# A change to a kernel

A Trainium2 kernel in raw Bass. Each change is traced through the code before it is run; then its result is given, and at the end why.

## The inputs

The reference program's inputs, by name, type and shape:

~~~text
L0_attn_a_x: float32 [4, 1024, 128]
L0_attn_a_Wk: float32 [128, 128]
L0_attn_a_Wq: float32 [128, 128]
L0_attn_a_Wv: float32 [128, 128]
L0_attn_a_Wo: float32 [128, 128]
L0_attn_a_bo: float32 [128]
L0_attn_a_kln_w: float32 [8]
L0_attn_a_kln_b: float32 [8]
L0_attn_a_qln_w: float32 [8]
L0_attn_a_qln_b: float32 [8]
L0_attn_b_ternary_factor_u: float32 [1024, 128]
L0_attn_b_ternary_factor_v: float32 [1024, 128]
L0_ffn_ln1_g: float32 [128]
L0_ffn_ln1_b: float32 [128]
L0_ffn_attn_w: float32 [128, 128]
L0_ffn_ln2_g: float32 [128]
L0_ffn_ln2_b: float32 [128]
L0_ffn_gate_w: float32 [8, 128]
L0_ffn_gate_proj: float32 [8, 512, 128]
L0_ffn_up_proj: float32 [8, 512, 128]
L0_ffn_down_proj: float32 [8, 128, 512]
~~~

## The kernel

This version passes the check below. Parts that the changes do not touch are left out, as marked.

~~~python
from contextlib import ExitStack
import concourse.bass as bass
from concourse import mybir
F32 = mybir.dt.float32
F32R = mybir.dt.float32r
BF16 = mybir.dt.bfloat16
U32 = mybir.dt.uint32
ALU = mybir.AluOpType
ACT = mybir.ActivationFunctionType
AX = mybir.AxisListType
P = 128
BATCH, SEQ, DIM = 4, 1024, 128
TILES = SEQ // P
ALL = BATCH * TILES
HALF = 512
EPS = 1e-5
HEADS, HD = 16, 8
GROUP = 4
GROUPS = HEADS // GROUP
STACK = P // GROUP
MASKED = -1e30
CH, RANK = 16, 64
MSG_SCALE = 0.03125
EXPERTS, INTER = 8, 512
BLOCKS = INTER // P
UNITS = EXPERTS * BLOCKS
GTOK = 4
def ds(start, size):
    return bass.DynSlice(start, size)
class Link:
    def __init__(self, eng, sem, base=0):
        self.eng, self.sem, self.base, self.n = eng, sem, base, 0
    def __call__(self, ins):
        self.n += 1
        ins.then_inc(self.sem, 1)
# ... lines 36 to 49 left out
def setup_phase(nc, d, k):
    with ExitStack() as ctx:
        def sb(name, shape, dt=F32):
            return ctx.enter_context(nc.sbuf_tensor(name, shape, dt))
        def sem(name):
            return ctx.enter_context(nc.semaphore(name))
# ... lines 56 to 84 left out
        def _(act):
            act.wait_ge(small_full, 1)
            act.copy(k["attn_wT"][:, :], small_turned[:, 0:DIM])
            act.copy(k["gate_wT"][:, :], small_turned[:, DIM:DIM + EXPERTS]).then_inc(copied, 1)
# ... lines 89 to 116 left out
def factors_phase(nc, d, k):
    with ExitStack() as ctx:
        def sem(name):
            return ctx.enter_context(nc.semaphore(name))
        turn = [ctx.enter_context(nc.psum_tensor(f"turn{i}", [P, HALF], F32)) for i in range(CH // 4)]
# ... lines 122 to 128 left out
        def _(act):
            act.dma_start(uv[RANK:P], d["v"].rearrange("(c r) z -> r c z", r=RANK)).then_inc(uv_in, 16)
            for i in range(1, CH // 4, 2):
                act.wait_ge(turn_full, i + 1)
                act.copy(k["uvT"][:, i * HALF:(i + 1) * HALF], turn[i][:, :])
        @block.vector
        def _(dve):
            dve.wait_ge(uv_in, 32)
            dve.tensor_scalar(k["uv"][:, :], k["uv"][:, :], MSG_SCALE, None, ALU.mult).then_inc(uv_scaled, 1)
            for i in range(0, CH // 4, 2):
                dve.wait_ge(turn_full, i + 1)
                dve.tensor_copy(k["uvT"][:, i * HALF:(i + 1) * HALF], turn[i][:, :])
        @block.tensor
        def _(pe):
            pe.wait_ge(uv_scaled, 1)
            for i in range(CH // 4):
                for j in range(4):
                    c = 4 * i + j
                    mm = pe.transpose(turn[i][:, j * P:(j + 1) * P], k["uv"][:, c * DIM:(c + 1) * DIM], k["ident"][:, :])
                mm.then_inc(turn_full, 1)
def attention_phase(nc, k):
    STEPS_BATCH = GROUPS * TILES
    SCORE_UNITS = GROUPS * 22
    MAX_UNITS = 43
    UNITS_AHEAD = 2 + TILES + 4 + MAX_UNITS + 2
    UNITS_BATCH = 2 + TILES + GROUPS * (4 + MAX_UNITS + 2 + 2) + 4
    LINKS_AHEAD = MOMENT_LINKS + 2 + 23 + 2
    LINKS = MOMENT_LINKS + 2 + 23 + GROUPS * (2 + 2) + 2
    with ExitStack() as ctx:
        def sb(name, shape, dt=F32):
            return ctx.enter_context(nc.sbuf_tensor(name, shape, dt))
        def sem(name):
            return ctx.enter_context(nc.semaphore(name))
# ... lines 162 to 164 left out
        zT = sb("a_zT", [P, SEQ])
        qk = sb("a_qk", [P, TILES, 2, HEADS, HD])
        prob = [sb(f"a_prob{i}", [P, GROUP, SEQ]) for i in range(2)]
        qk_sum, qk_var, qk_dev, qk_rstd = (sb(n, [P, TILES * 2 * HEADS]) for n in ("a_qk_sum", "a_qk_var", "a_qk_dev", "a_qk_rstd"))
        v_next = sb("a_v_next", [P, TILES, HEADS, HD])
        v1 = sb("a_v1", [P, TILES, HEADS, STACK])
        q_st = sb("a_q_st", [P, TILES, HEADS, STACK])
        k_st = sb("a_k_st", [P, TILES, HEADS, STACK])
        qT = [sb(f"a_qT{i}", [P, SEQ], F32R) for i in range(2)]
        qmT = [sb(f"a_qmT{i}", [P, SEQ], F32R) for i in range(2)]
        kT = [sb(f"a_kT{i}", [P, GROUP, SEQ], F32R) for i in range(2)]
        maxima = sb("a_maxima", [P, TILES, GROUP, 2])
        oT = sb("a_oT", [P, SEQ])
        o_den = [sb(f"a_o_den{i}", [P, 4, GROUP]) for i in range(2)]
        o_tok = sb("a_o_tok", [P, TILES, HEADS, HD])
        o_tokT = sb("a_o_tokT", [P, SEQ])
        qk_sq = o_tokT[:, :].rearrange("p (t h s) -> p t h s", h=HEADS, s=HD)
        proj = [sb(f"a_proj{i}", [P, 4, DIM]) for i in range(2)]
        score = [ctx.enter_context(nc.psum_tensor(f"a_score{i}", [P, SEQ], F32)) for i in range(2)]
        o_acc = ctx.enter_context(nc.psum_tensor("a_o_acc", [P, SEQ], F32))
        unit = [ctx.enter_context(nc.psum_tensor(f"a_unit{i}", [P, HALF], F32)) for i in range(2)]
        cleared, link_sem, var_ready, dev_ready, z_ready, stack_ready, shift_ready = (
            sem(n) for n in ("a_cleared", "a_link", "a_var_ready", "a_dev_ready", "a_z_ready", "a_stack_ready", "a_shift_ready"))
        v_ready = sem("a_v_ready")
        unit_full, score_full, o_free, kT_cleared = (sem(n) for n in ("a_unit_full", "a_score_full", "a_o_free", "a_kT_cleared"))
        unit_free = [sem(f"a_unit_free{i}") for i in range(2)]
        prob_ready = [sem(f"a_prob_ready{i}") for i in range(2)]
        pv_done = [sem(f"a_pv_done{i}") for i in range(2)]
        block = ctx.enter_context(nc.Block())
        def max_units():
            for qt in range(TILES):
                w = (qt + 1) * P
                if w <= HALF:
                    per = min(GROUP, HALF // w) if w != 384 else 1
                    for h in range(0, GROUP, per):
                        yield qt, range(h, h + per), 0, w, True, 0
                else:
                    for h in range(GROUP):
                        yield qt, range(h, h + 1), 0, HALF, False, 0
                        yield qt, range(h, h + 1), HALF, w - HALF, True, 1
        MAXES = list(max_units())
        assert len(MAXES) == MAX_UNITS
# ... lines 207 to 216 stand in the diff
        class Units:
            def __init__(self, b, ahead):
                self.b, self.n = b, ahead - 1
            def next(self):
                self.n += 1
                return unit[self.n % 2]
            def wait_empty(self, eng):
                eng.wait_ge(unit_free[self.n % 2], self.b * (UNITS_BATCH // 2) + self.n // 2 + 1)
            def wait_full(self, eng):
                eng.wait_ge(unit_full, self.b * UNITS_BATCH + self.n + 1)
            def wait_emptied(self, eng, n):
                eng.wait_ge(unit_free[n % 2], self.b * (UNITS_BATCH // 2) + n // 2 + 2)
            def free(self):
                return unit_free[self.n % 2]
        @block.tensor
        def _(pe):
            pe.wait_ge(cleared, 5)
            scores_done = []
            for g in range(GROUPS):
                for j in range(TILES):
                    scores_done.append((scores_done or [0])[-1] + len(score_units(j)[0]))
            def program(b, u, ahead, last):
                scores_made = [0]
                def turn(srcs):
                    out = u.next()
                    u.wait_empty(pe)
                    for i, s in enumerate(srcs):
                        mm = pe.transpose(out[:, i * P:(i + 1) * P], s, k["ident"][:, :])
                    mm.then_inc(unit_full, 1)
# ... lines 246 to 254 stand in the diff
                    pe.matmul(out[:, 0:3 * DIM], zT[:, t * P:(t + 1) * P], k["w_qkv"][:, :], start=True, stop=True)\
                      .then_inc(unit_full, 1)
                def maxima_unit(g, n):
                    qt, heads, first, width, masked, _ = MAXES[n]
                    out = u.next()
                    u.wait_empty(pe)
                    for i, h in enumerate(heads):
                        o = out[:, i * width:(i + 1) * width]
                        mm = pe.matmul(o, qT[g % 2][:, qt * P:(qt + 1) * P], kT[g % 2][:, h, first:first + width],
                                       start=True, stop=not masked)
                        if masked:
                            mm = pe.matmul(o[:, width - P:width], k["ident16"][:, :], k["mask"][:, :],
                                           start=False, stop=True)
                    mm.then_inc(unit_full, 1)
                def turn_shifted(g):
                    pe.wait_ge(shift_ready, b * GROUPS + g + 1)
                    return [turn([heads_of(q_st, g % GROUPS, t) for t in range(4 * i, 4 * i + 4)]) for i in range(2)]
                def scores(g, j, beside):
                    groups, width = score_units(j)
                    lo = j * P
                    base = SEQ - width
                    for heads in groups:
                        s = scores_made[0]
                        scores_made[0] += 1
                        out = score[s % 2]
                        pe.wait_ge(prob_ready[s % 2], b * (SCORE_UNITS // 2) + s // 2 + 1)
                        for i, h in enumerate(heads):
                            at = i * width - base
                            lhs = kT[g % 2][:, h, lo:lo + P]
                            first = True
                            for q0, q1 in ((lo, max(lo, HALF)), (max(lo, HALF), SEQ)):
                                if q0 == q1:
                                    continue
                                mm = pe.matmul(out[:, at + q0:at + q1], lhs, qmT[g % 2][:, q0:q1], start=True, stop=not first)
# ... lines 289 to 293 left out
                        beside()
                def weigh(g, j, beside):
                    step = g * TILES + j
                    if j == 0:
                        pe.wait_ge(o_free, b * GROUPS + g + 1)
                        if g == 0:
                            pe.wait_ge(v_ready, b + 1)
                    done = scores_done[step]
                    for i in range(2):
                        pe.wait_ge(prob_ready[i], b * (SCORE_UNITS // 2) + (done + 1 - i) // 2 + 1)
                    lo = j * P
                    for q0, q1 in ((lo, max(lo, HALF)), (max(lo, HALF), SEQ)):
                        if q0 == q1:
                            continue
                        for h in range(GROUP):
                            mm = pe.matmul(o_acc[h * STACK:(h + 1) * STACK, q0:q1], v1[:, j, g * GROUP + h, :],
                                           prob[step % 2][:, h, q0:q1], start=(j == 0),
                                           stop=(j == (3 if q1 == HALF else TILES - 1)))
                        if q1 == HALF:
                            beside()
                    mm.then_inc(pv_done[step % 2], 1)
                def turn_out(g):
                    pe.wait_ge(o_free, b * GROUPS + g + 2)
                    for i in range(2):
                        out = u.next()
                        u.wait_empty(pe)
                        for t in range(4):
                            mm = pe.transpose(out[:, t * P:(t + 1) * P], oT[:, (4 * i + t) * P:(4 * i + t + 1) * P], k["ident"][:, :])
                        mm.then_inc(unit_full, 1)
                    return u.n
                if ahead:
                    pe.wait_ge(z_ready, 1)
                    for i in range(2):
                        turn([z[:, t, :] for t in range(4 * i, 4 * i + 4)])
                    for n in (u.n - 1, u.n):
                        u.wait_emptied(pe, n)
# ... lines 330 to 336 stand in the diff
                    for n in turn_shifted(0):
                        u.wait_emptied(pe, n)
                    return
                shifted = stacks = []
                for g in range(GROUPS):
                    follows = g + 1 < GROUPS or not last
                    for j in range(TILES):
                        todo = list(max_slice(g, j)) if follows else []
                        places = len(score_units(j)[0]) + (2 if 1 <= j <= 4 else 1)
                        share = -(-len(todo) // places)
                        def beside(count=share):
                            for n in todo[:count]:
                                maxima_unit(g + 1, n)
                            del todo[:count]
# ... lines 351 to 380 stand in the diff
                out_units = [turn([o_tok[:, t, :, :].rearrange("p h s -> p (h s)") for t in range(4 * i, 4 * i + 4)])
                             for i in range(2)]
                for i in range(2):
                    u.wait_emptied(pe, out_units[i])
                    out = u.next()
                    u.wait_empty(pe)
                    for t in range(4):
                        mm = pe.matmul(out[:, t * P:(t + 1) * P], o_tokT[:, (4 * i + t) * P:(4 * i + t + 1) * P],
                                       k["w_o"][:, :], start=True, stop=True)
                    mm.then_inc(unit_full, 1)
                assert last or u.n + 1 == UNITS_AHEAD + UNITS_BATCH, (u.n + 1, UNITS_AHEAD + UNITS_BATCH)
            program(0, Units(0, 0), True, False)
            with pe.Fori(0, BATCH - 1) as b:
                program(b, Units(b, UNITS_AHEAD), False, False)
            program(BATCH - 1, Units(BATCH - 1, UNITS_AHEAD), False, True)
        @block.scalar
        def _(act):
            act.wait_ge(kT_cleared, 1)
            def program(b, u, ahead, last):
                nb = 0 if ahead else b + 1
                def token_dev():
                    act.wait_ge(var_ready, 2 * nb + 1)
                    act.activation(dev[:, :], spread[:, :], ACT.Sqrt).then_inc(dev_ready, 1)
                def head_dev():
                    act.wait_ge(var_ready, 2 * nb + 2)
                    act.activation(qk_dev[:, :], qk_var[:, :], ACT.Sqrt).then_inc(dev_ready, 1)
                def projected(t):
                    src = u.next()
                    u.wait_full(act)
                    act.copy(qk[:, t, :, :, :].rearrange("p a h s -> p (a h s)"), src[:, 0:2 * DIM])
                    act.copy(v_next[:, t, :, :], src[:, 2 * DIM:3 * DIM].rearrange("p (h s) -> p h s", s=HD))\
                       .then_inc(u.free(), 1)
                def values():
# ... lines 414 to 428 stand in the diff
                    for t in range(TILES):
                        projected(t)
# ... lines 431 to 437 stand in the diff
                    act.wait_ge(pv_done[1], b * (STEPS_BATCH // 2) + (g + 1) * TILES // 2 + 1)
                    act.copy(oT[:, :], o_acc[:, :]).then_inc(o_free, 1)
                for g in range(GROUPS):
                    follows = g + 1 < GROUPS or not last
                    for j in range(TILES):
                        step = g * TILES + j
                        groups, width = score_units(j)
                        lo, base = j * P, SEQ - width
                        act.wait_ge(pv_done[step % 2], b * (STEPS_BATCH // 2) + step // 2 + 1)
                        for heads in groups:
                            act.wait_ge(score_full, b * SCORE_UNITS + s + 1)
                            src = score[s % 2][:, :].rearrange("p (h q) -> p h q", q=width)
# ... lines 450 to 461 stand in the diff
                            if (g, j) == (0, TILES - 1):
                                u.n += 2
                            if g == 1:
                                projected(j)
# ... lines 466 to 477 stand in the diff
                for i in range(2):
                    src = u.next()
                    u.wait_full(act)
                    act.copy(o_tokT[:, i * HALF:(i + 1) * HALF], src[:, :]).then_inc(u.free(), 1)
                u.n += 2
                assert s == SCORE_UNITS and (last or u.n + 1 == UNITS_AHEAD + UNITS_BATCH)
            program(0, Units(0, 0), True, False)
            with act.Fori(0, BATCH - 1) as b:
                program(b, Units(b, UNITS_AHEAD), False, False)
            program(BATCH - 1, Units(BATCH - 1, UNITS_AHEAD), False, True)
        @block.gpsimd
        def _(pool):
            start_free(pool, *unit_free, *prob_ready, *pv_done, o_free)
            pool.memset(k_st[:, :, :, :], 0.0).then_inc(cleared, 1)
            pool.wait_ge(cleared, 1)
            pool.memset(k_st[:, :, :, 3 * HD:3 * HD + 2], 1.0).then_inc(cleared, 1)
            pool.memset(v1[:, :, :, HD + 1:STACK], 0.0).then_inc(cleared, 1)
            pool.memset(v1[:, :, :, HD:HD + 1], 1.0).then_inc(cleared, 1)
            pool.memset(q_st[:, :, :, :], 0.0).then_inc(cleared, 1)
        @block.vector
        def _(dve):
            for i in range(2):
                ins = dve.memset(kT[i][:, :, :].bitcast(F32), 0.0)
            ins.then_inc(kT_cleared, 1)
            dve.wait_ge(cleared, 5)
            def program(b, u, link, ahead, last):
# ... lines 504 to 506 left out
                def token_moments():
                    for t in range(TILES):
                        ins = dve.bn_stats(stats[:, t, :], x_tile(t))
                    link(ins)
                    row_moments(dve, link, stats, mean[:, :], spread[:, :], work[:, :], TILES).then_inc(var_ready, 1)
                def token_norm():
                    dve.wait_ge(dev_ready, 2 * nb + 1)
                    link(dve.reciprocal(rstd[:, :], dev[:, :]))
                    for t in range(TILES):
                        ins = dve.tensor_scalar(z[:, t, :], x_tile(t), mean[:, t:t + 1], rstd[:, t:t + 1], ALU.subtract, ALU.mult)
                    ins.then_inc(z_ready, 1)
                def token_turned():
                    for i in range(2):
                        src = u.next()
                        u.wait_full(dve)
                        dve.tensor_copy(zT[:, i * HALF:(i + 1) * HALF], src[:, :]).then_inc(u.free(), 1)
                ROWS = TILES * HEADS
                rows = [P, TILES, HEADS, HD]
                def per_head(stat, a):
                    return stat[:, a * ROWS:(a + 1) * ROWS].rearrange("p (t h) -> p t h", h=HEADS)
                def spread_over(stat, a):
                    return per_head(stat, a).unsqueeze(3).broadcast_to(rows)
                def head_moments(a):
                    one = qk[:, :, a, :, :]
                    link(dve.tensor_reduce(per_head(qk_sum, a), one, AX.X, ALU.add))
                    link(dve.tensor_scalar(per_head(qk_sum, a), per_head(qk_sum, a), 1.0 / HD, None, ALU.mult))
                    link(dve.tensor_tensor(one, one, spread_over(qk_sum, a), ALU.subtract))
                    link(dve.tensor_tensor(qk_sq[:, :, :, :], one, one, ALU.mult))
                    link(dve.tensor_reduce(per_head(qk_var, a), qk_sq[:, :, :, :], AX.X, ALU.add))
                def head_spread():
                    dve.tensor_scalar(qk_var[:, :], qk_var[:, :], 1.0 / HD, EPS, ALU.mult, ALU.add).then_inc(var_ready, 1)
                def head_rstd():
                    dve.wait_ge(dev_ready, 2 * nb + 2)
                    link(dve.reciprocal(qk_rstd[:, :], qk_dev[:, :]))
                def head_norm(a):
                    one = qk[:, :, a, :, :]
                    link(dve.tensor_tensor(one, one, spread_over(qk_rstd, a), ALU.mult))
                    for i, op in enumerate((ALU.mult, ALU.add)):
                        w = k["ln_rows"][:, (2 * a + i) * HD:(2 * a + i + 1) * HD]
                        link(dve.tensor_tensor(one, one, w.unsqueeze(1).unsqueeze(1).broadcast_to(rows), op))
                def stack_keys():
                    kk = qk[:, :, 1, :, :]
                    link(dve.tensor_copy(k_st[:, :, :, 0:HD].bitcast(F32R), kk))
                    link(dve.tensor_tensor(k_st[:, :, :, 2 * HD:3 * HD].bitcast(F32R), kk, k_st[:, :, :, 0:HD], ALU.subtract))
                    link(dve.tensor_copy(k_st[:, :, :, HD:2 * HD], k_st[:, :, :, 0:HD]))
                def stack_queries():
                    q = qk[:, :, 0, :, :]
                    link(dve.tensor_copy(q_st[:, :, :, 0:HD].bitcast(F32R), q))
# ... lines 555 to 565 stand in the diff
                    u.wait_full(dve)
                    dve.tensor_reduce(maxima[:, qt, heads[0]:heads[-1] + 1, part],
                                      src[:, 0:len(heads) * width].rearrange("p (h w) -> p h w", w=width),
                                      AX.X, ALU.max).then_inc(u.free(), 1)
                def shift(g):
                    u.wait_emptied(dve, u.n)
                    link(dve.tensor_tensor(maxima[:, 4:TILES, :, 0], maxima[:, 4:TILES, :, 0], maxima[:, 4:TILES, :, 1], ALU.max))
                    heads = slice(g % GROUPS * GROUP, (g % GROUPS + 1) * GROUP)
                    hi, lo = q_st[:, :, heads, 3 * HD], q_st[:, :, heads, 3 * HD + 1]
# ... lines 575 to 581 stand in the diff
                        u.wait_full(dve)
                        o = src[:, :].rearrange("p (t h s) -> p t h s", t=4, s=STACK)
                        link(dve.reciprocal(o_den[i][:, :, :], o[:, :, :, HD]))
                        ins = dve.tensor_tensor(o_tok[:, 4 * i:4 * i + 4, g * GROUP:(g + 1) * GROUP, :], o[:, :, :, 0:HD],
                                                o_den[i][:, :, :].unsqueeze(3).broadcast_to([P, 4, GROUP, HD]), ALU.mult)
                        ins.then_inc(u.free(), 1)
                if ahead:
                    token_moments()
                    token_norm()
                    token_turned()
                    u.n += TILES
                    for n in (u.n - 1, u.n):
                        u.wait_emptied(dve, n)
                    for a in range(2):
                        head_moments(a)
                    head_spread()
                    head_rstd()
                    for a in range(2):
# ... lines 600 to 607 stand in the diff
                    assert link.n == LINKS_AHEAD, (link.n, LINKS_AHEAD)
                    return
                for g in range(GROUPS):
                    follows = g + 1 < GROUPS or not last
                    for j in range(TILES):
# ... lines 613 to 622 stand in the diff
                            if (g, j) == (0, 6):
                                token_norm()
                            if (g, j) == (0, TILES - 1):
                                token_turned()
                            if g == 1:
                                u.n += 1
                                projected = u.n
                            if (g, j) == (2, 1):
                                for n in (projected - 1, projected):
                                    u.wait_emptied(dve, n)
                                head_moments(0)
                            if (g, j) == (2, 2):
                                head_moments(1)
                                head_spread()
# ... lines 637 to 643 stand in the diff
                            head_norm(0)
                        if j == 2 and g > 0:
                            normalise(g - 1)
                normalise(GROUPS - 1)
                u.n += 2
                for i in range(2):
                    src = u.next()
                    u.wait_full(dve)
                    o = src[:, :].rearrange("p (t e) -> p t e", e=DIM)
                    bo = k["bo_rows"][:, :].unsqueeze(1).broadcast_to([P, 4, DIM])
                    link(dve.tensor_tensor(proj[i][:, :, :], o, bo, ALU.add))
                    x4 = k["x"][:, ds(b * TILES * DIM + i * HALF, HALF)]
                    ins = dve.tensor_tensor(x4, x4, proj[i][:, :, :].rearrange("p t e -> p (t e)"), ALU.add)
                    ins.then_inc(u.free(), 1)
                assert last or u.n + 1 == UNITS_AHEAD + UNITS_BATCH
                assert last or link.n == LINKS, (link.n, LINKS)
            program(0, Units(0, 0), Link(dve, link_sem), True, False)
            with dve.Fori(0, BATCH - 1) as b:
                program(b, Units(b, UNITS_AHEAD), Link(dve, link_sem, LINKS_AHEAD + b * LINKS), False, False)
            program(BATCH - 1, Units(BATCH - 1, UNITS_AHEAD), Link(dve, link_sem, LINKS_AHEAD + (BATCH - 1) * LINKS), False, True)
def moe_phase(nc, d, k, name):
    GROUPS_ALL = ALL // GTOK
    COLS = GTOK * DIM
    HALF_UNITS = UNITS // 2
    CHUNKS = 3 * EXPERTS
    RAWS = 4
    PART = CHUNKS // 3
    LOW = 32
    with ExitStack() as ctx:
        def sb(n, shape, dt=F32):
            return ctx.enter_context(nc.sbuf_tensor(f"{name}_{n}", shape, dt))
        def sem(n):
            return ctx.enter_context(nc.semaphore(f"{name}_{n}"))
        def pair(n):
            return [ctx.enter_context(nc.psum_tensor(f"{name}_{n}{i}", [P, HALF], F32)) for i in range(2)]
# ... lines 679 to 717 left out
        def chunk(c):
            e, mat = divmod(c, 3)
            return e, mat, slice(e * INTER, (e + 1) * INTER)
# ... lines 721 to 723 left out
        def _(sp):
            for c in range(CHUNKS):
# ... lines 726 to 728 left out
                if mat == 2:
                    ins = sp.dma_start(raw[c % RAWS][:, :], d["down_proj"][e])
                else:
                    ins = sp.dma_start(raw[c % RAWS][:, :].rearrange("p (n h) -> p n h", h=DIM),
                                       d[("gate_proj", "up_proj")[mat]][e].rearrange("(n p) h -> p n h", p=P))
                ins.then_inc(raw_in[c % RAWS], 16)
        @block.tensor
        def _(pe):
# ... lines 737 to 780 left out
            def down(g, n):
                pe.wait_ge(in_lo_ready[n % 2], g * HALF_UNITS + n // 2 + 1)
                products(acc, 2, slice(n * DIM, (n + 1) * DIM), in_hi[n % 2], in_lo[n % 2],
# ... lines 784 to 790 left out
            def body(g, first):
                for n in range(UNITS):
                    e, ib = divmod(n, BLOCKS)
                    cols = slice(n * P, (n + 1) * P)
# ... lines 795 to 820 left out
                    elif not first:
# ... lines 822 to 833 left out
        def _(act):
            for i in range(3):
                act.wait_ge(var_ready, i + 1)
                act.activation(dev[:, :], spread[:, :], ACT.Sqrt).then_inc(dev_ready, 1)
                for c in range(i * PART, (i + 1) * PART):
                    _, mat, cols = chunk(c)
                    act.wait_ge(weight_full, c + 1)
                    act.copy(w_hi[mat][:, cols], out[c % 2][:, :]).then_inc(weight_hi, 1)
            with act.Fori(0, GROUPS_ALL // 2) as gg:
                for i in range(2):
                    act.wait_ge(normT_ready, GROUPS_ALL + 2 * gg + i + 2)
                    act.copy(tT[:, ds((2 * gg + i) * HALF, HALF)], normT[i][:, :]).then_inc(tT_ready[i], 1)
            act.wait_ge(gap_ready, 1)
            act.activation(ratio[:, :], second[:, :], ACT.Exp).then_inc(ratio_ready, 1)
            def copy_tokens(g):
                act.copy(t_hi[:, :], tokens(g)).then_inc(t_hi_ready, 1)
            def copy_comb(g):
                act.wait_ge(comb_turned, g + 1)
                act.copy(combT[:, :], back[:, :]).then_inc(combT_ready, 1)
            def scaled_high(step, e):
                act.wait_ge(scaled, step + 1)
                act.copy(ts_hi[e % 2][:, :], scaled32[:, :]).then_inc(ts_hi_ready, 1)
            def inner_high(g, n, first):
# ... lines 857 to 859 left out
                act.copy(in_hi[n % 2][:, :], inner[n % 2][:, :]).then_inc(in_hi_ready[n % 2], 1)
            def copy_acc(g):
                act.wait_ge(down_done[1], (g + 1) * HALF_UNITS)
                act.wait_ge(out_turned, g + 1)
                act.copy(outT[:, :], acc[:, :]).then_inc(acc_copied, 1)
            def body(g, first):
                for n in range(UNITS):
# ... lines 867 to 875 left out
                    elif not first:
# ... lines 877 to 902 left out
        def _(dve):
            link = Link(dve, link_sem)
            for e in range(EXPERTS):
                ins = dve.memset(rank[:, e:e + 1], float(EXPERTS - e))
            link(ins)
# ... lines 908 to 910 left out
            def moments(src, i):
                flat = stats[:, :, :].rearrange("p t s -> p (t s)")
                with dve.Fori(0, GROUPS_ALL) as g:
                    for t in range(GTOK):
                        at = g * GTOK + t
                        ins = dve.bn_stats(flat[:, ds(at * 6, 6)], src[:, ds(at * DIM, DIM)])
                    ins.then_inc(stats_done, 1)
# ... lines 918 to 925 left out
            def normalise(dst, src, g, t):
                at = g * GTOK + t
                return dve.tensor_scalar(dst, src[:, ds(at * DIM, DIM)], mean[:, ds(at, 1)], rstd[:, ds(at, 1)],
                                         ALU.subtract, ALU.mult)
            def turned(gg, turn_no):
                before = turn_no * GROUPS_ALL + 2 * gg
                for i in range(2):
                    for t in range(GTOK):
                        ins = normalise(norm[i][:, t * DIM:(t + 1) * DIM], h, 2 * gg + i, t)
                    ins.then_inc(norm_ready, 1)
# ... lines 936 to 942 left out
            with dve.Fori(0, GROUPS_ALL) as g:
                for t in range(GTOK):
                    ins = normalise(h[:, ds((g * GTOK + t) * DIM, DIM)], k["x"], g, t)
                ins.then_inc(y_done, 1)
# ... lines 947 to 968 left out
            def pick_first(dst, values, top):
                link(dve.tensor_reduce(top[:, :], values[:, :, :], AX.X, ALU.max))
                link(dve.tensor_tensor(dst[:, :, :], values[:, :, :], over_experts(top), ALU.is_equal))
                ranks = rank[:, :].unsqueeze(1).broadcast_to([P, ALL, EXPERTS])
                link(dve.tensor_tensor(dst[:, :, :], dst[:, :, :], ranks, ALU.mult))
                link(dve.tensor_reduce(first_at[:, :], dst[:, :, :], AX.X, ALU.max))
                link(dve.tensor_tensor(dst[:, :, :], dst[:, :, :], over_experts(first_at), ALU.is_equal))
# ... lines 976 to 1011 left out
            def body(g, first):
                for n in range(UNITS):
# ... lines 1014 to 1021 left out
                    elif not first:
# ... lines 1023 to 1045 left out
def message_phase(nc, k):
# ... lines 1047 to 1050 left out
    with ExitStack() as ctx:
        def sb(n, shape, dt=F32):
            return ctx.enter_context(nc.sbuf_tensor(f"m_{n}", shape, dt))
        def sem(n):
            return ctx.enter_context(nc.semaphore(f"m_{n}"))
# ... lines 1056 to 1058 left out
        zT = sb("zT", [P, SEQ])
        twice = [sb(f"twice{i}", [P, 2, 2, RANK]) for i in range(2)]
        u_st = [sb(f"u_st{i}", [P, SEQ], F32R) for i in range(2)]
        v_hi = [sb(f"v_hi{i}", [P, SEQ], F32R) for i in range(2)]
        v_lo = [sb(f"v_lo{i}", [P, SEQ], F32R) for i in range(2)]
        uv_tok = [sb(f"uv_tok{i}", [P, TILES, 2, RANK]) for i in range(2)]
        f_sig = [sb(f"f_sig{i}", [P, SEQ]) for i in range(2)]
        t_sig = [sb(f"t_sig{i}", [P, SEQ]) for i in range(2)]
        vuT = sb("vuT", [P, CH * SEQ])
        msgT = zT
        f_ps, t_ps, vu_ps = (ctx.enter_context(nc.psum_tensor(f"m_{n}", [P, SEQ], F32)) for n in ("f_ps", "t_ps", "vu_ps"))
# ... lines 1070 to 1076 left out
        class Units:
            def __init__(self, base, halves):
                self.base, self.halves, self.n = base, halves, -1
            def next(self):
                self.n += 1
                return unit[self.n % 2]
            def wait_empty(self, eng):
                eng.wait_ge(unit_free[self.n % 2], self.halves + self.n // 2 + 1)
            def wait_full(self, eng):
                eng.wait_ge(unit_full, self.base + self.n + 1)
            def wait_emptied(self, eng, n):
                eng.wait_ge(unit_free[n % 2], self.halves + n // 2 + 2)
            def free(self):
                return unit_free[self.n % 2]
# ... lines 1091 to 1099 left out
        def _(pe):
            def prepare(u, i, c, p, b):
                out = u.next()
# ... lines 1103 to 1114 left out
            def blocks(b, c, i, p):
                step = (b * CH + c) * TILES + i
                rows = slice(i * P, (i + 1) * P)
                pe.wait_ge(f_ready, step + 1)
                for n in range(2):
                    cols = slice(n * HALF, (n + 1) * HALF)
                    pe.matmul(f_ps[:, cols], u_st[p][:, rows], v_hi[p][:, cols], start=True, stop=False)
                    mm = pe.matmul(f_ps[:, cols], u_st[p][:, rows], v_lo[p][:, cols], start=False, stop=True)
                mm.then_inc(f_full, 1)
                pe.wait_ge(t_ready, step + 1)
                for n in range(2):
                    cols = slice(n * HALF, (n + 1) * HALF)
                    pe.matmul(t_ps[:, cols], v_hi[p][:, rows], u_st[p][:, cols], start=True, stop=False)
                    mm = pe.matmul(t_ps[:, cols], v_lo[p][:, rows], u_st[p][:, cols], start=False, stop=True)
                mm.then_inc(t_full, 1)
            def products(b, c, i, p):
# ... lines 1131 to 1135 left out
                for n in range(2):
                    cols = slice(n * HALF, (n + 1) * HALF)
# ... lines 1138 to 1140 left out
            with pe.Fori(0, BATCH) as b:
                u = units_at(b, 0)
                pe.wait_ge(z_ready, b + 1)
                for i in range(2):
                    out = u.next()
# ... lines 1146 to 1156 left out
                def body(b, c, p, last_pair):
                    last = last_pair and p == 1
                    u = units_at(b, 1 + PREP // 2 * (c + 1))
                    for i in range(TILES):
                        if i < TILES - 1:
                            blocks(b, c, i + 1, p)
                        elif not last:
# ... lines 1164 to 1172 left out
                for i in range(2):
                    out = u.next()
                    u.wait_empty(pe)
                    for c in range(CH):
                        mm = pe.matmul(out[:, :], k["uv"][:, c * DIM:(c + 1) * DIM], vuT[:, c * SEQ + i * HALF:c * SEQ + (i + 1) * HALF],
                                       start=(c == 0), stop=(c == CH - 1))
                    mm.then_inc(unit_full, 1)
                for i in range(2):
                    u.wait_emptied(pe, i)
                    out = u.next()
# ... lines 1183 to 1190 left out
        def _(act):
            def high_parts(u, p):
                for i in range(4):
                    src = u.next()
                    u.wait_full(act)
                    dst = (u_st, v_hi)[i // 2][p]
                    act.copy(dst[:, (i % 2) * HALF:(i % 2 + 1) * HALF], src[:, :]).then_inc(hi_ready, 1)
# ... lines 1198 to 1205 left out
            with act.Fori(0, BATCH) as b:
# ... lines 1207 to 1210 left out
                def body(b, c, p, last_pair):
                    last = last_pair and p == 1
                    u = units_at(b, 1 + PREP // 2 * (c + 1))
                    for i in range(TILES):
                        if i < TILES - 1:
                            sigmoids(b, c, i + 1)
                        elif not last:
                            sigmoids(b, c + 1, 0)
                        if i < 4 and not last:
                            src = u.next()
                            u.wait_full(act)
                            dst = (u_st, v_hi)[i // 2][1 - p]
                            act.copy(dst[:, (i % 2) * HALF:(i % 2 + 1) * HALF], src[:, :]).then_inc(hi_ready, 1)
                channels(act, b, body)
                u = units_at(b, 1 + PREP // 2 * CH)
                for i in range(2):
                    src = u.next()
                    u.wait_full(act)
                    act.copy(msgT[:, i * HALF:(i + 1) * HALF], src[:, :]).then_inc(u.free(), 1)
        @block.vector
        def _(dve):
            def prepared(u, i, c, p, b):
                src = u.next()
                u.wait_full(dve)
                cols = slice((i % 2) * HALF, (i % 2 + 1) * HALF)
                if i < 4:
                    dve.wait_ge(hi_ready, (b * CH + c) * 4 + i + 1)
                if i < 2:
                    ins = dve.tensor_tensor(u_st[p][RANK:P, cols], src[RANK:P, :], u_st[p][RANK:P, cols].bitcast(F32), ALU.subtract)
                elif i < 4:
                    ins = dve.tensor_tensor(v_lo[p][:, cols], src[:, :], v_hi[p][:, cols].bitcast(F32), ALU.subtract)
                else:
                    ins = dve.tensor_copy(uv_tok[p][:, 4 * (i - 4):4 * (i - 3), :, :].rearrange("p t a r -> p (t a r)"), src[:, :])
                ins.then_inc(u.free(), 1)
            def double(c, p):
                src = k["uvT"][:, ds(c * P, P)].rearrange("p (a r) -> p a r", a=2)
                for i in range(2):
                    ins = dve.tensor_scalar(twice[p][:, :, i, :], src, 1.0, None, ALU.mult)
                ins.then_inc(twice_ready, 1)
            with dve.Fori(0, BATCH) as b:
# ... lines 1251 to 1253 left out
                for t in range(TILES):
                    ins = dve.bn_stats(stats[:, t, :], x_tile(t))
                link(ins)
# ... lines 1257 to 1261 left out
                for t in range(TILES):
                    ins = dve.tensor_scalar(z[:, t, :], x_tile(t), mean[:, t:t + 1], rstd[:, t:t + 1], ALU.subtract, ALU.mult)
                ins.then_inc(z_ready, 1)
                u = units_at(b, 0)
                for i in range(2):
                    src = u.next()
                    u.wait_full(dve)
                    dve.tensor_copy(zT[:, i * HALF:(i + 1) * HALF], src[:, :]).then_inc(u.free(), 1)
                for i in range(PREP):
                    prepared(u, i, 0, 0, b)
                def body(b, c, p, last_pair):
# ... lines 1273 to 1279 left out
                    dve.tensor_copy(vuT[:, ds(c * SEQ, SEQ)], vu_ps[:, :]).then_inc(vu_free, 1)
# ... lines 1281 to 1283 left out
                for i in range(2):
                    src = u.next()
                    u.wait_full(dve)
                    x4 = k["x"][:, ds(b * TILES * DIM + i * HALF, HALF)]
                    dve.tensor_tensor(x4, x4, src[:, :], ALU.add).then_inc(u.free(), 1)
# ... lines 1289 to 1325 left out
def kernel(**inputs):
# ... lines 1327 to 1336 left out
    out = nc.dram_tensor("out_0_dram", (BATCH, SEQ, DIM), F32, kind="ExternalOutput").ap()
# ... lines 1338 to 1340 left out
~~~

## The check

Each version is built for the chip and then run in the instruction-level simulator with its race detector on. The run must end, and the outputs must be finite and agree with the reference within bounds. A version can fail by a data race, a semaphore race, a deadlock, NaN or inf, wrong values, a read of memory that it has not written, or a refusal by the build. The simulator fills memory that was never written with NaN and refuses most reads of bytes that still belong to an earlier tile. The race detector takes semaphore waits and drains, with what follows from them, as order. Queue order serves between TensorE's matmuls and transposes, except in the row-tile case below; on another engine it does not order a compute instruction's write after an earlier compute instruction's read, whatever the distance. It also counts as data races, when nothing orders them, two engines on one PSUM bank and 32-partition quadrant, reads included; two matmuls from different row tiles of one tiling mode into one bank and quadrant; and two Pool instructions in which different Q7 cores both read or both write the same 16 partitions, the cores being counted from each operand's start partition. A wait on an engine's compute instruction covers its earlier compute instructions. Most reads of SBUF or PSUM bytes last written under another tensor's name are refused, padding included.

## Change 1, to the kernel above

~~~diff
--- before.py
+++ after.py
@@ -207,10 +207,9 @@
         def stacks_at(g):
             return 0 if g + 1 < GROUPS else 1
         def max_slice(g, j):
-            i = j - stacks_at(g) - 1
-            return range(i * 9, min(i * 9 + 9, MAX_UNITS)) if 0 <= i < 5 else range(0)
-        def shift_at(g):
-            return stacks_at(g) + 6
+            ends = (0, 0, 8, 16, 24, 31, 37, MAX_UNITS, MAX_UNITS) if g + 1 < GROUPS else (0, 0, 0, 9, 18, 27, 35, MAX_UNITS, MAX_UNITS)
+            return range(ends[j], ends[j + 1])
+        assert all(MAXES[n][0] < 4 for g in range(GROUPS) for n in max_slice(g, stacks_at(g) + 1))
         def score_units(j):
             per = 1 if j < 4 else 2 if j < 6 else 4
             return [range(h, h + per) for h in range(0, GROUP, per)], SEQ // per
@@ -246,9 +245,8 @@
                     return u.n
                 def heads_of(stack, g, t):
                     return stack[:, t, g * GROUP:(g + 1) * GROUP, :].rearrange("p h s -> p (h s)")
-                def turn_stacks(g):
-                    return [turn([heads_of(s, g % GROUPS, t) for t in range(4 * i, 4 * i + 4)])
-                            for s in (q_st, k_st) for i in range(2)]
+                def turn_stacks(g, i):
+                    return [turn([heads_of(s, g % GROUPS, t) for t in range(4 * i, 4 * i + 4)]) for s in (q_st, k_st)]
                 def project(t):
                     out = u.next()
                     u.wait_empty(pe)
@@ -330,7 +328,8 @@
                     for t in range(TILES):
                         project(t)
                     pe.wait_ge(stack_ready, 1)
-                    for n in turn_stacks(0):
+                    turn_stacks(0, 0)
+                    for n in turn_stacks(0, 1):
                         u.wait_emptied(pe, n)
                     for n in range(MAX_UNITS):
                         maxima_unit(0, n)
@@ -351,30 +350,31 @@
                         if j == 0:
                             for n in shifted:
                                 u.wait_emptied(pe, n)
-                        if todo and j == stacks_at(g) + 1:
+                        if todo and stacks:
                             for n in stacks:
                                 u.wait_emptied(pe, n)
+                            stacks = []
                         scores(g, j, beside)
                         if follows and j == stacks_at(g):
                             if g + 1 == GROUPS:
                                 pe.wait_ge(stack_ready, b + 2)
-                            stacks = turn_stacks(g + 1)
+                            stacks = turn_stacks(g + 1, 0)
                         if j >= 1:
                             weigh(g, j - 1, beside)
-                        elif g >= 1:
-                            weigh(g - 1, TILES - 1, beside)
                         beside(len(todo))
+                        if follows and j == stacks_at(g) + 1:
+                            stacks = turn_stacks(g + 1, 1)
                         if not last and (g, j) == (0, TILES - 1):
                             pe.wait_ge(z_ready, b + 2)
                             for i in range(2):
                                 turn([z[:, t, :] for t in range(4 * i, 4 * i + 4)])
                         if not last and g == 1:
                             project(j)
-                        if follows and j == shift_at(g):
+                        if follows and j == TILES - 1:
                             shifted = turn_shifted(g + 1)
                         if j == 2 and g > 0:
                             turn_out(g - 1)
-                weigh(GROUPS - 1, TILES - 1, lambda: None)
+                    weigh(g, TILES - 1, lambda: None)
                 turned_out = turn_out(GROUPS - 1)
                 for n in (turned_out - 1, turned_out):
                     u.wait_emptied(pe, n)
@@ -414,15 +414,19 @@
                     for n in (u_values - 1, u_values):
                         u.wait_emptied(act, n)
                     act.copy(v1[:, :, :, 0:HD], v_next[:, :, :, :]).then_inc(v_ready, 1)
-                def spread_keys(g):
-                    u.n += 2
-                    for i in range(2):
-                        src = u.next()
-                        u.wait_full(act)
-                        for h in range(GROUP):
-                            rows = slice(h * STACK, (h + 1) * STACK)
-                            ins = act.copy(kT[g % 2][rows, h, i * HALF:(i + 1) * HALF], src[rows, :])
-                        ins.then_inc(u.free(), 1)
+                def spread_keys(g, i):
+                    u.n += 1
+                    src = u.next()
+                    u.wait_full(act)
+                    for h in range(GROUP):
+                        rows = slice(h * STACK, (h + 1) * STACK)
+                        ins = act.copy(kT[g % 2][rows, h, i * HALF:(i + 1) * HALF], src[rows, :])
+                    ins.then_inc(u.free(), 1)
+                def second_shifted(g):
+                    u.n += 1
+                    src = u.next()
+                    u.wait_full(act)
+                    act.copy(qmT[g % 2][:, HALF:SEQ], src[:, :]).then_inc(u.free(), 1)
                 if ahead:
                     token_dev()
                     u.n += 2
@@ -431,7 +435,10 @@
                     u_values = u.n
                     head_dev()
                     values()
-                    spread_keys(0)
+                    for i in range(2):
+                        spread_keys(0, i)
+                    u.n += MAX_UNITS
+                    second_shifted(0)
                     return
                 s = 0
                 def empty_out(g):
@@ -450,12 +457,12 @@
                             act.activation(prob[step % 2][:, heads[0]:heads[-1] + 1, lo:SEQ], src[:, :, lo - base:width],
                                            ACT.Exp).then_inc(prob_ready[s % 2], 1)
                             s += 1
-                        if j == 0 and g > 0:
-                            empty_out(g - 1)
                         if follows and j == stacks_at(g):
-                            spread_keys(g + 1)
+                            spread_keys(g + 1, 0)
                         if follows:
                             u.n += len(max_slice(g, j))
+                        if follows and j == stacks_at(g) + 1:
+                            spread_keys(g + 1, 1)
                         if not last:
                             if (g, j) == (0, 4):
                                 token_dev()
@@ -466,12 +473,12 @@
                                 u_values = u.n
                             if (g, j) == (2, 4):
                                 head_dev()
-                        if follows and j == shift_at(g):
-                            u.n += 2
+                        if follows and j == TILES - 1:
+                            second_shifted(g + 1)
                         if j == 2 and g > 0:
                             u.n += 2
                             act.wait_ge(unit_full, b * UNITS_BATCH + u.n + 1)
-                empty_out(GROUPS - 1)
+                    empty_out(g)
                 if not last:
                     values()
                 u.n += 2
@@ -555,11 +562,11 @@
                     link(dve.tensor_tensor(q_st[:, :, :, HD:2 * HD].bitcast(F32R), q, q_st[:, :, :, 0:HD], ALU.subtract))
                     link(dve.tensor_copy(q_st[:, :, :, 2 * HD:3 * HD], q_st[:, :, :, 0:HD]))
                     dve.memset(q_st[:, :, :, 3 * HD:3 * HD + 2], 0.0).then_inc(stack_ready, 1)
-                def empty_queries(dst):
-                    for i in range(2):
-                        src = u.next()
-                        u.wait_full(dve)
-                        dve.tensor_copy(dst[:, i * HALF:(i + 1) * HALF], src[:, :]).then_inc(u.free(), 1)
+                def empty_queries(dst, i):
+                    src = u.next()
+                    u.wait_full(dve)
+                    dve.tensor_copy(dst[:, i * HALF:(i + 1) * HALF], src[:, :]).then_inc(u.free(), 1)
+                    u.n += 1
                 def maxima_unit(n):
                     qt, heads, _, width, _, part = MAXES[n]
                     src = u.next()
@@ -575,7 +582,7 @@
                     link(dve.tensor_scalar(hi.bitcast(F32R), maxima[:, :, :, 0], -1.0, None, ALU.mult))
                     dve.scalar_tensor_tensor(out=lo.bitcast(F32R), in0=maxima[:, :, :, 0], scalar=-1.0, in1=hi,
                                              op0=ALU.mult, op1=ALU.subtract).then_inc(shift_ready, 1)
-                    empty_queries(qmT[g % 2])
+                    empty_queries(qmT[g % 2], 0)
                 def normalise(g):
                     for i in range(2):
                         src = u.next()
@@ -600,8 +607,8 @@
                         head_norm(a)
                     stack_keys()
                     stack_queries()
-                    empty_queries(qT[0])
-                    u.n += 2
+                    for i in range(2):
+                        empty_queries(qT[0], i)
                     for n in range(MAX_UNITS):
                         maxima_unit(n)
                     shift(0)
@@ -613,10 +620,11 @@
                         if not last and (g, j) == (3, 0):
                             stack_queries()
                         if follows and j == stacks_at(g):
-                            empty_queries(qT[(g + 1) % 2])
-                            u.n += 2
+                            empty_queries(qT[(g + 1) % 2], 0)
                         for n in max_slice(g, j) if follows else ():
                             maxima_unit(n)
+                        if follows and j == stacks_at(g) + 1:
+                            empty_queries(qT[(g + 1) % 2], 1)
                         if not last:
                             if (g, j) == (0, 3):
                                 token_moments()
@@ -637,7 +645,7 @@
                             if (g, j) == (2, 5):
                                 head_rstd()
                                 head_norm(1)
-                        if follows and j == shift_at(g):
+                        if follows and j == TILES - 1:
                             shift(g + 1)
                         if not last and (g, j) == (2, 7):
                             stack_keys()
~~~

### Trace

1. The diff, in order.
 - `max_slice` gets explicit `ends`, `shift_at` goes, and an assert bounds the units at `stacks_at(g) + 1`.
 - PE `turn_stacks(g, i)` makes one q unit and one k unit per half.
 - The ahead part calls it twice.
 - The PE main loop puts the second half one step later, `turn_shifted` at j = 7, and `weigh(g, 7)` at the end of its own g.
 - ACT: `spread_keys(g, i)` handles one half, and new `second_shifted` copies a unit into `qmT[g % 2][:, HALF:SEQ]`.
 - ACT: `empty_out(g)` moves to the end of g.
 - DVE: `empty_queries(dst, i)` copies one half and skips one unit. `shift` uses it once and runs at j = 7.
 - Banks touched: `unit[0..1]`, `o_acc`. Semaphores include `unit_full`, `unit_free`, `prob_ready`, `shift_ready`, `o_free`, `pv_done`.

2. Slices. For g < 3, j = 0..7 give 0, 8, 8, 8, 7, 6, 6, 0 units, which sum to 43. For g = 3 they give 0, 0, 9, 9, 9, 8, 8, 0, also 43. `MAXES` has 1 + 2 + 4 + 4 = 11 units with qt < 4 and then 32 more. The assert needs indices 0..7 and 0..8, all below 11, so it holds. Those units read only columns 0..511 of `qT` and `kT`, which is the half already turned.

3. Ahead numbering. PE makes z 0,1; projections 2..9; q 10, k 11, q 12, k 13; maxima 14..56; shifted 57,58. ACT skips 0,1, takes 2..9, then 11 and 13, adds 43 to reach 56, skips 57 and takes 58. DVE takes 0,1, then 10 and 12, the maxima, then 57, and ends at 58. All three agree with `UNITS_AHEAD` = 59. For unit 12 PE waits for `unit_free[0]` at 8: one initial count plus frees of 0, 2, ..., 12. That closes.

4. Main loop numbering, batch 0, from 59.
 - g = 0: q,k at j = 0, then 8 maxima, q,k at j = 1, the remaining 35 maxima, z pair and shifted pair at j = 7: 51 units, 59..109.
 - ACT at (0,7) adds 2 and then runs `second_shifted`; DVE runs `token_turned` and then `shift`. The order matches.
 - g = 1: at j = 1 each engine places the second stack pair before the projection, and at j = 2 the turned output comes after it. 4 + 43 + 8 + 2 + 2 = 59 units, 110..168.
 - g = 2: 51 units, 169..219, the shifted pair being 218 and 219.
 - g = 3 puts its second stacks at j = 2 before `turn_out(2)`, on all three engines.

 The batch total stays 218.

5. Can maxima read a half before it is copied? At j = 1 `if todo and stacks` waits for the first q and k units, then clears the list. `turn_stacks(g + 1, 1)` refills it and j = 2 waits again before units with qt of 4 or more. For g = 3 those waits fall at j = 2 and j = 3. Every copied half is waited for before its use.

6. Does `shift` still have its maxima? It opens with `u.wait_emptied(dve, u.n)`. At (0,7) `u.n` is a z unit that DVE frees itself. At (1,7) it is projection 7, freed by ACT. The sequence there is max 41, max 42, projection 6, projection 7, so max 42 shares the bank with projection 7, and the awaited count includes DVE's own release of max 42. That covers the earlier reductions. ACT reaches `projected(7)` without needing this shift, so no cycle forms.

7. The moved weigh and `empty_out`. `weigh(g, 7)` waits for both `prob_ready` counts at step 8g + 7. ACT's exponentials for that step precede `second_shifted`, whose unit PE issued before this weigh. `empty_out(g)` waits for `pv_done[1]` at 16b + 4(g + 1) + 1, exactly the odd steps through 8g + 7. `weigh(g + 1, 0)` waits for `o_free` at 4b + g + 2, which `empty_out(g)` supplies. `oT` was last read by `turn_out(g - 1)`, and ACT waited on its unit at j = 2. No race and no deadlock here.

8. `second_shifted` writes the upper half of `qmT`, an F32R SBUF tile, from a PSUM bank. That is legal for ScalarE. Its full wait follows PE's older `scores` on that buffer. At j = 0 of the next g, PE waits for both shifted units, one freed by DVE and one by ACT. Across a batch, the unit waits of `turn_out(3)` include those frees.

9. Who still tells DVE that PE has finished reading `q_st`? `turn_shifted(g)` reads it twice: tiles 0..3 for the first unit and 4..7 for the second. The old `empty_queries(qmT[g % 2])` ran `u.wait_full(dve)` for both. The new `empty_queries(qmT[g % 2], 0)` waits for one, and `u.n += 1` skips the other with no wait.
 For most g this is harmless: the next `shift` writes the hi/lo columns of other heads. At (2,7) of a program with `last` false, the next writer is different. PE transposes `heads_of(q_st, 3, t)`, heads 12..15, into units 218 and 219. DVE waits only for `unit_full` >= 219, which the first set raises; the second set raises it to 220.

10. What stands between that wait and the overwrite? DVE copies unit 218 into `qmT`, then runs `stack_keys()` at (2,7): three DVE instructions on `qk` and `k_st`, ordered by `link`. The printed `head_norm(0)` and `normalise` neighbours add no wait on unit 219 there, j = 2 being long past. At (3,0), the first statement of the j body is `stack_queries()`, whose first instruction is `dve.tensor_copy(q_st[:, :, :, 0:HD].bitcast(F32R), q)`. It writes all tiles and heads, so it covers tiles 4..7 and heads 12..15, columns 0..7. The omitted part of `Link` concerns DVE's own `link_sem`, which PE's second transpose set never increments in printed code. The next `wait_full` of DVE, for the stacks of g = 3, comes at j = 1, after the write. `empty_queries` for the following stacks therefore closes nothing.

11. Could another engine carry the order? ACT waits for 220 in `second_shifted(3)` and then frees unit 219, but DVE waits for no such free before (3,0). The Trainium skill's architecture page says the engines run in parallel and synchronise only through semaphores, so the length of `stack_keys` is no order. The write after PE's read stays open.

12. Weighing. Numbering, slices, accumulator hand-over and waits close, and nothing suggests a build refusal or a hang. The open pair is PE's read of `q_st` tiles 4..7 for unit 219 against DVE's `stack_queries` in every non-last program, first in batch 0. Missing on every schedule, that order should be reported as a data race even if the values come out right.

Verdict before the run: it fails with a data race (chance of passing: 4 in 100).

### Result

The version failed with a data race.

~~~text
RaceCondition: Single-core race (core 0)
WRITE(a_q_st) without proper synchronization with prior op READ(a_q_st) which is PE instruction #844, but this WRITE is only synchronized with PE instructions through #843.
Prior Instruction I-1585 :  PE Matmult wait:S[a_unit_free1]>=R[PE_tmp_1577] out=[dt.float32@a_unit1_set:[[512, 128], [1, 128]]] in=[dt.float32@ident_set:[[128, 128], [1, 128]], dt.float32@a_q_st_set+2432:[[4096, 128], [1, 128]]] start_tensor_calc=True stop_tensor_calc=True is_transpose=True tile_size=(128, 128) tile_position=(0, 0) 
Current Instruction I-5216 : DVE TensorCopy wait:S[a_link]>=R[DVE_tmp_5213] out=[dt.float32r@a_q_st_set:[[4096, 128], [32, 128], [1, 8]]] in=[dt.float32@a_qk_set:[[2048, 128], [256, 8], [1, 128]]]  update:S[a_link]++1
~~~

## Trying a fix

Steps 9 to 11 found it: PE #844, I-1585, reads a_q_st+2432, tile 4, head 12, into a_unit1 as unit 219. DVE's I-5216 in stack_queries is covered only through #843, the end of unit 218. The shift needs the skipped full wait.

~~~diff
--- before.py
+++ after.py
@@ -584,4 +584,5 @@
                                              op0=ALU.mult, op1=ALU.subtract).then_inc(shift_ready, 1)
                     empty_queries(qmT[g % 2], 0)
+                    u.wait_full(dve)
                 def normalise(g):
                     for i in range(2):
~~~

After `empty_queries`, `u.n` names the second shifted unit, so DVE waits for `unit_full` at 220 before (3,0) overwrites `q_st`. PE needs no later DVE work to make that unit, so no cycle appears; no numbering or link count changes. The stack halves are already covered by full waits of later maxima. The remaining risk is a second fault hidden behind this race, in the moved weigh or the cross-batch order. Chance of passing: 92 in 100.

The patched version passed the check.

The run confirms that waiting for the second shifted unit closes the race and that the check finds no second fault behind it; the patched version was not run on a chip. The patch cures the fault. It sits in every `shift`, though only the one at (2,7) of a non-last program needs it, so `stack_keys()` and `head_norm(0)` also queue behind that wait. A wait directly before `stack_queries()` at (3,0) would leave that overlap.

## Why change 1 failed

The rule that decides is on the Trainium skill's architecture page: engines synchronise only through semaphores, and unsynchronised access to the same memory is a real hazard. Before the change DVE emptied both shifted halves itself, so its second `u.wait_full(dve)` also guarded the later overwrite of `q_st`. On a chip, PE could transpose new queries: only the time that the DVE work in between takes stands against it, and that is no order. The failing version was not run on a chip.

The trace in hindsight. The trace's verdict was right. Steps 9 and 10 decided it, and both hold. Recounted: 51 + 59 + 51 units from 59 reach 219, g = 3 and the six closing units reach 276, and 59 + 218 = 277 agrees. The slices sum to 43 both ways, and the emptied wait on unit 12 needs `unit_free[0]` at 8. The message settles step 11's question: nothing carried the order from PE to DVE. The doubts closed in steps 5 to 8 drew no report, though the failing run stopped at its first fault; the patched version, which keeps those lines, passed.

To carry over. When the emptying of a PSUM unit moves to another engine, check whether the old engine's full wait also guarded its later overwrite of the matmul's SBUF source; here `q_st` lost that guard when DVE skipped unit 219.
